# A change to a kernel

A Trainium2 kernel in raw Bass. Each change is traced through the code before it is run; then its result is given, and at the end why.

## The inputs

From the reference program:

~~~python
kernel_name = 'mk_adaln_d1_jaxref_r8_9ca452'
_drawn_inputs = setup_inputs
def setup_inputs(seed: int=0):
    np.random.seed(seed)
    _w = jnp.asarray
    def _L0_attn_setup():
        import jax, jax.numpy as jnp
        import numpy as np
        B, T, C, H = (2, 256, 128, 16)
        D_K = C // H
        key = jax.random.key(seed)
        kx, kq, kk, kv, ko = jax.random.split(key, 5)
        std_qkv = (2.0 / (C + H * D_K)) ** 0.5
        std_o = (2.0 / (H * D_K + C)) ** 0.5
        return {'x': jax.random.normal(kx, (B, T, C), dtype=jnp.float32), 'Q': jax.random.normal(kq, (C, H, D_K), dtype=jnp.float32) * std_qkv, 'K': jax.random.normal(kk, (C, H, D_K), dtype=jnp.float32) * std_qkv, 'V': jax.random.normal(kv, (C, H, D_K), dtype=jnp.float32) * std_qkv, 'O': jax.random.normal(ko, (H * D_K, C), dtype=jnp.float32) * std_o}
    _L0_attn_in = _L0_attn_setup()
    def _L0_ffn_setup():
        import jax, jax.numpy as jnp
        import numpy as np
        E = 8
        K = 2
        CAP_FACTOR = 1.0
        key = jax.random.key(seed)
        ks = jax.random.split(key, 5)
        B, T, C, H = (4, 256, 128, 512)
        x = jax.random.normal(ks[0], (B, T, C), dtype=jnp.float32)
        Wr = jax.random.normal(ks[1], (C, E), dtype=jnp.float32) * 0.02
        br = jnp.zeros((E,), jnp.float32)
        W1 = jax.random.normal(ks[2], (E, C, H), dtype=jnp.float32) * 0.02
        b1 = jnp.zeros((E, H), jnp.float32)
        W2 = jax.random.normal(ks[3], (E, H, C), dtype=jnp.float32) * 0.02
        b2 = jnp.zeros((E, C), jnp.float32)
        return {'x': x, 'Wr': Wr, 'br': br, 'W1': W1, 'b1': b1, 'W2': W2, 'b2': b2}
    _L0_ffn_in = _L0_ffn_setup()
    _L0_c = _w((lambda *s: np.random.randn(*s).astype(np.float32) * 0.05)(8, 128))
    _L0_wmod = _w((lambda *s: np.random.randn(*s).astype(np.float32) * 0.05)(128, 6 * 128) * 128 ** (-0.5))
    _d = {'L0_attn_x': _L0_attn_in['x'], 'L0_attn_Q': _L0_attn_in['Q'], 'L0_attn_K': _L0_attn_in['K'], 'L0_attn_V': _L0_attn_in['V'], 'L0_attn_O': _L0_attn_in['O'], 'L0_ffn_Wr': _L0_ffn_in['Wr'], 'L0_ffn_br': _L0_ffn_in['br'], 'L0_ffn_W1': _L0_ffn_in['W1'], 'L0_ffn_b1': _L0_ffn_in['b1'], 'L0_ffn_W2': _L0_ffn_in['W2'], 'L0_ffn_b2': _L0_ffn_in['b2'], 'L0_c': _L0_c, 'L0_wmod': _L0_wmod}
    _x0 = _d['L0_attn_x']
    _d['L0_attn_x'] = jax.random.normal(jax.random.fold_in(jax.random.key(seed), 1), (8, 512, 128), dtype=_x0.dtype)
    del _x0
    return _d
def setup_inputs(seed=0):
    import zlib
    import numpy as np
    out = dict(_drawn_inputs(seed))
    spreads = {'L0_ffn_br': (0.0, 0.498), 'L0_ffn_b1': (0.0, 0.8), 'L0_ffn_b2': (0.0, 0.588)}
    factors = {'L0_ffn_Wr': 4.224, 'L0_ffn_W1': 7.452, 'L0_ffn_W2': 6.787}
    for name, (base, spread) in spreads.items():
        noise = np.random.default_rng([zlib.crc32(name.encode()), seed]).standard_normal(out[name].shape)
        drawn = base * np.exp(spread * noise) if base else spread * noise
        out[name] = jnp.asarray(drawn.astype(out[name].dtype))
    for name, factor in factors.items():
        out[name] = (out[name] * factor).astype(out[name].dtype)
    return out
~~~

## The kernel

This version passes the check below. Parts that the changes do not touch are left out, as marked.

~~~python
from contextlib import ExitStack
import concourse.bass as bass
from concourse import mybir
F32 = mybir.dt.float32
BF16 = mybir.dt.bfloat16
U32 = mybir.dt.uint32
ALU = mybir.AluOpType
ACT = mybir.ActivationFunctionType
AX = mybir.AxisListType
P = 128
B, T, C, H = 8, 512, 128, 16
D = C // H
NT = T // P
N = B * T
E = 8
FF = 512
NF = FF // P
CAP = N * 2 // E
ROW = C + 2
FAR = 1.0e6
NEG = -3.0e38
EPS = 1e-5
SCALE = float(D) ** 0.5
HALVES = 2
HH = H // HALVES
ORDER = [0, 2, 4, 6, 1, 3, 5, 7]
PARTS = 3
QROWS = PARTS * D
SROWS = 96
MROW = 96
UNITS = ([(0, p, 1) for p in range(8)] + [(1, p, 1) for p in range(8)]
         + [(2, p, 2) for p in range(0, 8, 2)] + [(3, p, 4) for p in range(0, 8, 4)])
UH = len(UNITS)
UB = HALVES * UH
GROUPS = [range(0, 4), range(4, 8), range(8, 12), range(12, 16), range(16, 20), range(20, 22)]
GB = HALVES * len(GROUPS)
AT = {7: 0, 11: 1, 15: 2, 19: 3, 1: 4, 3: 5}
SRING = 3
PRING = UH // 2
def width(kind):
    return T - P * kind
def group_of(u):
    return [n for n, g in enumerate(GROUPS) if u in g][0]
def sbank(s):
    return s % SRING if s < UB - UB % SRING else s - (UB - UB % SRING)
def sbank_before(s):
    for back in range(1, UB):
        if sbank((s - back) % UB) == sbank(s):
            return (1, s - back + UB) if s < back else (0, s - back)
def adaln_moe_kernel(nc, x, wq, wk, wv, wo, wr, br, w1, b1, w2, b2, cT, wmod, out):
    ctx = ExitStack()
    with ctx:
        def sb(name, shape, dt=F32):
            return ctx.enter_context(nc.sbuf_tensor(name, shape, dt))
        def sem(name):
            return ctx.enter_context(nc.semaphore(name))
        qd = nc.dram_tensor("q_parts_dram", [QROWS, H, T], BF16).ap()
        kd = nc.dram_tensor("k_parts_dram", [5 * D, H, T], BF16).ap()
        modd = nc.dram_tensor("mod_dram", [B, 4 * C], F32).ap()
        slots = nc.dram_tensor("slots_dram", [E * CAP, ROW], F32).ap()
        picks = nc.dram_tensor("picks_dram", [2 * N, C], F32).ap()
# ... lines 62 to 114 left out
        on = sb("on", [P, NT, C])
        oT = sb("oT", [P, T])
        wo_ga = sb("wo_ga", [P, C])
        h2 = sb("h2", [P, NT, C])
        rows = sb("rows", [P, 2, 2, NT, ROW])
        h2T = sb("h2T", [P, T])
        lg = sb("lg", [P, NT, E])
# ... lines 122 to 138 left out
        over = sb("over", [P, 2, NT])
        index = sb("index", [P, 2, 2, NT], U32)
        qf = qrows[:, :, :, :].rearrange("p a h t -> p (a h t)").bitcast(F32)
        kf = krows[:, :, :, :].rearrange("p a h t -> p (a h t)").bitcast(F32)
        hid = qf[:, 0:2 * NF * T].rearrange("p (a k t) -> p a k t", a=2, k=NF)
        slotT = qf[:, 4096:4096 + 2 * T].rearrange("p (a t) -> p a t", a=2)
        ysum = qf[:, 5120:5120 + T].rearrange("p (j c) -> p j c", j=NT)
        yout = qf[:, 5632:5632 + 2 * T].rearrange("p (a j c) -> p a j c", a=2, j=NT)
        two = kf.rearrange("p (b k j c) -> p b k j c", b=B, k=2, j=NT)
        slotin = qf[:, 6656:6656 + 2 * NT * ROW].rearrange("p (a j c) -> p a j c", a=2, j=NT)
        gate = sb("gate", [P, 4, NT])
        dest = sb("dest", [P, 4, NT], U32)
        ps = ctx.enter_context(nc.psum_tensor("ps", [P, 8, T], F32))
        SB_, TB, OB, M0, M1 = 0, SRING, 5, 6, 7
        m1b = ps[:, M1, :].bitcast(BF16)
        names = """x0_in x_in wqkv_in wo_in mod_w_in route_w_in b_in prefilled mod_stored modB_in
        c_exp c_one c_rec c_silu modT_mm modrow_mm mod_T mod_row mod_sgn mod_sgn1 mod_abs mod_max mod_out
        consts ident0 consts_b carry0 clear0 clear1 cleared0 cleared1 vclear vones
        s1_sum s1_cen s1_var s1_v s1_rstd s1_norm s1_tr h1_ready
        q_mm k_mm v_mm v_copied q1 q2 q3 qr k1 k2 k3 kr v_placed
        qk_stored half0_loaded half1_loaded
        scored maxed n1 nr n2 nr2 n3 m_tr m_copied mrow0_in mrow1_in
        shifted expd masked pved o_copied o_tr o_rec o_norm oT_tr oT_copied proj_mm wo_ga x1_done
        s2_sum s2_cen s2_var s2_v s2_rstd s2_norm h2_a h2_b rows_a rows_b h2T_tr h2T_copied logit_mm
        r_log r_top1 r_eq1 r_pick1 r_best1 r_hot1 r_log2 r_top2 r_eq2 r_pick2 r_best2 r_hot2 r_sel
        g_gap g_exp g_den g_one g_two id_set rank_mm r_rank r_carry r_slot r_prod r_prod2 r_myrank r_myslot
        r_over r_index scattered id_next table_in
        w_in0 w_in1 slot_in0 slot_in1 slot_tr slot_T hid_mm hid_done y_mm y_add y_done gate_done dest_done picked0 picked1
        two_sum two_gb x2_done out_done""".split()
        S = {n: sem(n) for n in names}
        two_in = [sem(f"two_in{b}") for b in range(B)]
        block = ctx.enter_context(nc.Block())
        def begun(b):
            return not isinstance(b, int) or 0 <= b < B
        def earlier(b, back=1):
            return not isinstance(b, int) or b >= back
        def timeline(eng, step):
            for t in range(-2, B + 2):
                step(t, t % 2)
        @block.sync
        def _(sp):
            sp.dma_start(xall[:, 0], x[0].rearrange("(j p) c -> p j c", p=P)).then_inc(S["x0_in"], 16)
            sp.dma_start(cT_sb[:, :], cT).then_inc(S["mod_w_in"], 16)
            sp.dma_start(wmod_sb, wmod).then_inc(S["mod_w_in"], 16)
            sp.dma_start(wq_sb[:, :], wq).then_inc(S["wqkv_in"], 16)
            sp.dma_start(wk_sb[:, :], wk).then_inc(S["wqkv_in"], 16)
            sp.dma_start(wv_sb[:, :], wv).then_inc(S["wqkv_in"], 16)
            sp.dma_start(xall[:, 1:B], x[1:B].rearrange("b (j p) c -> p b j c", p=P)).then_inc(S["x_in"], 16)
            sp.dma_start(wo_sb[:, :], wo).then_inc(S["wo_in"], 16)
            sp.dma_start(wr_sb[:, :], wr).then_inc(S["route_w_in"], 16)
            sp.dma_start(br_sb[:, :], br.partition_broadcast(P)).then_inc(S["route_w_in"], 16)
            sp.dma_start(b1_sb[:, :], b1).then_inc(S["b_in"], 16)
            sp.dma_start(b2_sb[:, :, :], b2.partition_broadcast(P)).then_inc(S["b_in"], 16)
# ... lines 192 to 200 left out
            def prefill(t):
                if t == 0:
                    sp.dma_start(slots.rearrange("(p n) c -> p n c", p=P),
                                 empty[:, None, :].to_broadcast([P, E * CAP // P, ROW])).then_inc(S["prefilled"], 16)
                if t == 1:
                    sp.dma_start(picks.rearrange("(p n m) c -> p n (m c)", p=P, m=T // C),
                                 zeros[:, None, :].to_broadcast([P, 2 * N // P // 4, T])).then_inc(S["prefilled"], 16)
            def load_rows(b, par, half):
                heads = slice(half * HH, (half + 1) * HH)
                done = S["half0_loaded" if half == 0 else "half1_loaded"]
                for j in range(PARTS):
                    r = slice(j * QROWS, (j + 1) * QROWS)
                    sp.dma_start(qrows[r, par, heads], qd[:, heads]).then_inc(done, 16)
                    sp.dma_start(krows[r, par, heads], kd[j * D:j * D + QROWS, heads]).then_inc(done, 16)
            def load_maxima(b, par, half):
                heads = slice(half * HH, (half + 1) * HH)
                sp.wait_ge(S["m_copied"], 2 * b + half + 1)
                for i in range(PARTS):
                    sp.dma_start(qrows[MROW + i:MROW + i + 1, par, heads],
                                 mT[i * HH:(i + 1) * HH, half]).then_inc(S[f"mrow{half}_in"], 16)
            def step(t, u):
                prep, att = t + 2, t
                if begun(att):
                    load_maxima(att, u, 1)
                prefill(t)
                if begun(prep):
                    if earlier(prep):
                        sp.wait_ge(S["half0_loaded"], 96 * prep)
                        sp.wait_ge(S["half1_loaded"], 96 * prep)
                    sp.wait_ge(S["q3"], prep + 1)
                    sp.dma_start(qd.rearrange("(a d) h t -> (d h) a t", a=PARTS), qpart[:, :, :])\
                      .then_inc(S["qk_stored"], 16)
                    sp.wait_ge(S["k3"], prep + 1)
                    sp.dma_start(kd[0:QROWS].rearrange("(a d) h t -> (d h) a t", a=PARTS), kpart[:, :, :])\
                      .then_inc(S["qk_stored"], 16)
                    sp.dma_start(kd[QROWS:5 * D].rearrange("(a d) h t -> (d h) a t", a=2), kpart[:, 0:2, :])\
                      .then_inc(S["qk_stored"], 16)
                    sp.wait_ge(S["qk_stored"], 48 * (prep + 1))
                    if not earlier(prep, 2):
                        sp.wait_ge(S[f"clear{u}"], 2)
                    if begun(att):
                        sp.wait_ge(S["shifted"], UB * att + UH)
                    load_rows(prep, u, 0)
                if begun(t + 1):
                    load_maxima(t + 1, 1 - u, 0)
                if begun(prep):
                    if begun(att):
                        sp.wait_ge(S["shifted"], UB * att + UB)
                    load_rows(prep, u, 1)
            timeline(sp, step)
            def load_slots(n, q, e):
                if earlier(n, 2):
                    sp.wait_ge(S["slot_tr"], n - 1)
                    sp.wait_ge(S["dest_done"], n - 1)
                sp.dma_start(slotin[:, q % 2], slots[bass.ds(n * T, T), :].rearrange("(j p) c -> p j c", p=P))\
                  .then_inc(S[f"slot_in{q % 2}"], 16)
            def load_expert(e, par):
                if earlier(e, 2):
                    sp.wait_ge(S["y_mm"], 2 * e - 2)
                sp.dma_start(w1_sb[:, par], w1[e]).then_inc(S[f"w_in{par}"], 16)
                sp.dma_start(w2_sb[:, par], w2[e].rearrange("(k p) c -> p k c", p=P)).then_inc(S[f"w_in{par}"], 16)
            load_expert(0, 0)
            load_expert(1, 1)
            sp.wait_ge(S["scattered"], 16 * 2 * NT * B)
            for n in range(4):
                load_slots(n, n, n // 2)
            with sp.Fori(1, E // 2) as i:
                for q in range(4):
                    if q % 2 == 0:
                        load_expert(2 * i + q // 2, q // 2)
                    load_slots(4 * i + q, q, 2 * i + q // 2)
            for par in range(2):
                sp.wait_ge(S[f"picked{par}"], 16 * NT * E)
            pv = picks.rearrange("(k b j p) c -> b k p j c", k=2, b=B, p=P)
            for b in range(B):
                for k in range(2):
                    sp.dma_start(two[:, b, k], pv[b, k]).then_inc(two_in[b], 16)
            with sp.Fori(0, B) as b:
                sp.wait_ge(S["x2_done"], b + 1)
                sp.dma_start(out[b].rearrange("(j p) c -> p j c", p=P), xall[:, b]).then_inc(S["out_done"], 16)
            sp.wait_ge(S["out_done"], 16 * B)
        @block.tensor
        def _(pe):
            mm = nc.tensor.matmul
            pe.wait_ge(S["mod_w_in"], 32)
            pe.wait_ge(S["c_silu"], 1)
            for j in range(2):
                last = mm(ps[:, M0, j * B:(j + 1) * B], wmod_sb[:, j * C:(j + 1) * C], csilu[:, :],
                          start=True, stop=True)
            last.then_inc(S["modT_mm"], 1)
# ... lines 291 to 296 left out
            def prepare(b, u, s):
                if s == 13:
                    pe.wait_ge(S["s1_norm"], NT * (b + 1))
                    if begun(b - 2):
                        pe.wait_ge(S["m_copied"], 2 * b - 2)
                    elif earlier(b):
                        pe.wait_ge(S["v_copied"], b)
                    for j in range(NT):
# ... lines 305 to 318 left out
            def maxima_T(b, half):
                pe.wait_ge(S["n3"], 2 * b + half + 1)
                for j in range(NT):
                    last = nc.tensor.transpose(m1b[0:PARTS * HH, j * P:(j + 1) * P],
                                               mparts[:, half, j].rearrange("p a h -> p (a h)"), identb[:, :])
                last.then_inc(S["m_tr"], 1)
            def score(b, u, s):
# ... lines 326 to 334 left out
                for i in range(nh):
                    h = half * HH + pos + i
                    mm(bank[:, i * w:(i + 1) * w], qrows[0:SROWS, u, h, qb * P:(qb + 1) * P],
                       krows[0:SROWS, u, h, 0:w], start=(i == 0), stop=False, skip_group_check=True)
                diag = bank[:, 0:nh * w].rearrange("p (n w) -> p n w", n=nh)[:, :, qb * P:w]
                mm(diag, identb[:, :], mask[:, 0:nh, :], start=False, stop=True,
                   skip_group_check=True).then_inc(S["scored"], 1)
            def shifted(b, u, s):
# ... lines 343 to 356 left out
            def values(b, u, half, g):
# ... lines 358 to 363 left out
                for v in GROUPS[g]:
                    kind, pos, nh = UNITS[v]
                    w = width(kind)
                    for i in range(nh):
                        grp, slt = (pos + i) % 4, (pos + i) // 4
                        head = half * HH + ORDER[pos + i]
                        last = mm(ps[32 * grp:32 * grp + 32, OB, kind * P:T], vpad[:, u, kind, head, :],
                                  prob[:, (half * UH + v) % PRING, i * w:(i + 1) * w],
                                  start=(kind == 0 and slt == 0), stop=(kind == 3 and slt == 1),
                                  skip_group_check=True)
                last.then_inc(S["pved"], 1)
            def sums_T(b, half):
                pe.wait_ge(S["o_copied"], 2 * b + half + 1)
                for j in range(NT):
                    last = nc.tensor.transpose(ps[:, M0, j * P:(j + 1) * P], oS[:, half, j * P:(j + 1) * P],
                                               ident[:, :])
                last.then_inc(S["o_tr"], 1)
# ... lines 381 to 400 left out
            def route(b, u, s):
                if s == 1:
                    pe.wait_ge(S["h2_b"], b + 1)
                    if begun(b + 1):
                        pe.wait_ge(S["o_norm"], 4 * b + 6)
                    for j in range(NT):
                        last = nc.tensor.transpose(ps[:, M0, j * P:(j + 1) * P], rows[:, u, 0, j, 0:C],
                                                   ident[:, :])
                    last.then_inc(S["h2T_tr"], 1)
                if s == 4:
                    if not earlier(b):
                        pe.wait_ge(S["route_w_in"], 32)
                    pe.wait_ge(S["h2T_copied"], b + 1)
                    for j in range(NT):
                        last = mm(ps[:, M0, j * E:(j + 1) * E], h2T[:, j * P:(j + 1) * P], wr_sb[:, :],
                                  start=True, stop=True)
                    last.then_inc(S["logit_mm"], 1)
                if s == 16:
                    pe.wait_ge(S["r_sel"], b + 1)
                    pe.wait_ge(S["r_log"], b + 1)
                    if begun(b + 1):
                        pe.wait_ge(S["oT_copied"], b + 2)
                    for j in range(NT + 1):
                        reg = ps[:, M0, j * E:(j + 1) * E]
                        for k in range(j):
                            last = mm(reg, onesb[:, :], sel[:, k, :], start=(k == 0), stop=(j == NT and k == j - 1))
                        if j < NT:
                            last = mm(reg, upper[:, :], sel[:, j, :], start=(j == 0), stop=True)
                    last.then_inc(S["rank_mm"], 1)
            def step(t, u):
                for s in range(UB):
                    if begun(t + 2):
                        prepare(t + 2, u, s)
                    if begun(t - 1):
                        output(t - 1, 1 - u, s)
                    if begun(t - 2):
                        route(t - 2, u, s)
                    if s == 9 and begun(t):
                        pe.wait_ge(S["m_copied"], 2 * t + 1)
                        maxima_T(t, 1)
                    if s == 30 and begun(t):
                        if begun(t - 1):
                            pe.wait_ge(S["x1_done"], t)
                        sums_T(t, 0)
                    if s == 31 and begun(t + 1):
                        if begun(t + 2):
                            pe.wait_ge(S["v_copied"], t + 3)
                        else:
                            pe.wait_ge(S["m_copied"], 2 * t + 2)
                        maxima_T(t + 1, 0)
                    if begun(t + 1):
                        score(t + 1, 1 - u, s)
                    if begun(t):
                        shifted(t, u, s)
                    half, v = divmod(s, UH)
                    if v in AT:
                        g = AT[v]
                        if g < 4 and begun(t):
                            values(t, u, half, g)
                        if g >= 4 and half == 1 and begun(t):
                            values(t, u, 0, g)
                        if g >= 4 and half == 0 and begun(t - 1):
                            values(t - 1, 1 - u, 1, g)
            timeline(pe, step)
            def up(n, q, pair):
                if q % 2 == 0:
                    pe.wait_ge(S[f"w_in{q // 2}"], 32 * (pair + 1))
                pe.wait_ge(S["slot_T"], n + 1)
                for k in range(NF):
                    if earlier(n):
                        pe.wait_ge(S["hid_done"], NF * (n - 1) + k + 1)
                    mm(ps[:, k, :], w1_sb[:, q // 2, k * P:(k + 1) * P], slotT[:, q % 2, :],
                       start=True, stop=True).then_inc(S["hid_mm"], 1)
            def slots_T(n, q, e):
                pe.wait_ge(S[f"slot_in{q % 2}"], 16 * (e + 1))
                if earlier(n):
                    pe.wait_ge(S["slot_T"], n)
                for j in range(NT):
                    last = nc.tensor.transpose(ps[:, 6, j * P:(j + 1) * P], slotin[:, q % 2, j, 0:C], ident[:, :])
                last.then_inc(S["slot_tr"], 1)
            def down(n, q, e):
                pe.wait_ge(S["hid_done"], NF * (n + 1))
                if earlier(n, 2):
                    pe.wait_ge(S["y_add"], n - 1)
                for j in range(NT):
                    for k in range(NF):
                        last = mm(ps[:, 4 + q % 2, j * P:(j + 1) * P], hid[:, q % 2, k, j * P:(j + 1) * P],
                                  w2_sb[:, q // 2, k, :], start=(k == 0), stop=(k == NF - 1))
                last.then_inc(S["y_mm"], 1)
# ... lines 490 to 512 left out
        def _(act):
            fn = nc.scalar.activation
            act.wait_ge(S["mod_w_in"], 32)
            fn(csig[:, :], cT_sb[:, :], ACT.Exp, scale=-1.0).then_inc(S["c_exp"], 1)
            act.wait_ge(S["modrow_mm"], 1)
            fn(mrow, ps[0:B, M1, :], ACT.Copy).then_inc(S["mod_row"], 1)
            act.wait_ge(S["mod_T"], 2)
            def prepare(b, u, s):
                if s == 3:
# ... lines 522 to 525 left out
                    for j in range(NT):
                        fn(l1q[:, j, :], l1[:, j, :], ACT.Square, accum_out=l1s[:, 1, j:j + 1]).then_inc(S["s1_var"], 1)
                if s == 10:
                    act.wait_ge(S["s1_rstd"], b + 1)
                    for j in range(NT):
                        fn(l1[:, j, :], l1[:, j, :], ACT.Copy, scale=l1s[:, 3, j:j + 1]).then_inc(S["s1_norm"], 1)
                if s == 14:
                    act.wait_ge(S["s1_tr"], b + 1)
                    fn(h1T[:, :], ps[:, M1, :], ACT.Identity, bias=saT[:, bass.ds(b, 1)],
                       scale=caT[:, bass.ds(b, 1)]).then_inc(S["h1_ready"], 1)
                for (z, z32, part, s1) in (("q", q32, qpart, 17), ("k", k32, kpart, 21)):
                    if s == s1:
                        act.wait_ge(S[z + "_mm"], b + 1)
                        if earlier(b):
                            act.wait_ge(S["qk_stored"], 48 * b)
                        fn(part[:, 0, :], ps[:, M1, :], ACT.Copy).then_inc(S[z + "1"], 1)
                    if s == s1 + 3:
                        act.wait_ge(S[z + "r"], b + 1)
                        if earlier(b):
                            act.wait_ge(S["qk_stored"], 48 * b)
                        fn(part[:, 1, :], z32[:, :], ACT.Copy).then_inc(S[z + "2"], 1)
                if s == 25:
                    act.wait_ge(S["v_mm"], b + 1)
                    if earlier(b):
                        act.wait_ge(S["v_placed"], b)
                    fn(vtmp[:, :, :], ps[:, M1, :].rearrange("p (j c) -> p j c", j=NT), ACT.Copy)\
                        .then_inc(S["v_copied"], 1)
            def copy_maxima(b, half):
                act.wait_ge(S["m_tr"], 2 * b + half + 1)
                if earlier(b):
                    act.wait_ge(S[f"mrow{half}_in"], 48 * b)
                fn(mT[:, half, :], m1b[0:PARTS * HH, 0:T], ACT.Copy).then_inc(S["m_copied"], 1)
            def exps(b, u, s):
                half, (kind, pos, nh) = s // UH, UNITS[s % UH]
                w = nh * width(kind)
                if s == 0 and not earlier(b):
                    act.wait_ge(S["mod_stored"], 16)
                act.wait_ge(S["shifted"], UB * b + s + 1)
                v = s - PRING
                if v >= 0:
                    act.wait_ge(S["pved"], GB * b + len(GROUPS) * (v // UH) + group_of(v % UH) + 1)
                elif earlier(b):
                    act.wait_ge(S["pved"], GB * (b - 1) + len(GROUPS) + group_of((v + UB) % UH) + 1)
                fn(prob[:, s % PRING, 0:w], ps[:, TB + s % 2, 0:w], ACT.Exp, scale=SCALE)\
                    .then_inc(S["expd"], 1)
            def copy_sums(b, half):
                act.wait_ge(S["pved"], GB * b + len(GROUPS) * (half + 1))
                if earlier(b):
                    act.wait_ge(S["o_tr"], 2 * b + half - 1)
                fn(oS[:, half, :], ps[:, OB, :], ACT.Copy).then_inc(S["o_copied"], 1)
            def output(b, u, s):
                if s == 5:
                    copy_sums(b, 1)
                if s == 15:
                    act.wait_ge(S["oT_tr"], b + 1)
                    if earlier(b):
                        act.wait_ge(S["proj_mm"], b)
                    fn(oT[:, :], ps[:, M0, :], ACT.Copy).then_inc(S["oT_copied"], 1)
                if s == 28:
                    act.wait_ge(S["s2_cen"], b + 1)
                    if earlier(b):
                        act.wait_ge(S["s2_v"], b)
                        act.wait_ge(S["s2_var"], NT * b)
                    for j in range(NT):
                        fn(l2q[:, j, :], l2[:, j, :], ACT.Square, accum_out=l2s[:, 1, j:j + 1]).then_inc(S["s2_var"], 1)
                if s == 35:
                    act.wait_ge(S["s2_rstd"], b + 1)
                    for j in range(NT):
                        fn(l2[:, j, :], l2[:, j, :], ACT.Copy, scale=l2s[:, 3, j:j + 1]).then_inc(S["s2_norm"], 1)
                if s == 41:
                    act.wait_ge(S["h2_b"], b + 1)
                    if earlier(b, 2):
                        act.wait_ge(S["scattered"], 16 * 2 * NT * (b - 1))
                    fn(rows[:, u, 1, :, 0:C], rows[:, u, 0, :, 0:C], ACT.Copy).then_inc(S["rows_b"], 1)
            def route(b, u, s):
                if s == 2:
                    act.wait_ge(S["h2T_tr"], b + 1)
                    if earlier(b):
                        act.wait_ge(S["logit_mm"], b)
                    fn(h2T[:, :], ps[:, M0, :], ACT.Copy).then_inc(S["h2T_copied"], 1)
                if s == 13:
                    act.wait_ge(S["g_gap"], b + 1)
                    if earlier(b):
                        act.wait_ge(S["g_two"], b)
                    fn(gexp[:, :], gap[:, :], ACT.Exp).then_inc(S["g_exp"], 1)
            def step(t, u):
                for s in range(UB):
                    if begun(t + 2):
                        prepare(t + 2, u, s)
                    if begun(t - 1):
                        output(t - 1, 1 - u, s)
                    if begun(t - 2):
                        route(t - 2, u, s)
                    if s == 10 and begun(t):
                        copy_maxima(t, 1)
                    if s == 27 and begun(t):
                        copy_sums(t, 0)
                    if s == 32 and begun(t + 1):
                        copy_maxima(t + 1, 0)
                    if begun(t):
                        exps(t, u, s)
            timeline(act, step)
            act.wait_ge(S["g_two"], B)
            fn(gexp[:, 0:1], gexp[:, 0:1], ACT.Gelu).then_inc(S["table_in"], 1)
            def gelu(n, q, e):
                if not earlier(n):
                    act.wait_ge(S["b_in"], 32)
                if earlier(n, 2):
                    act.wait_ge(S["y_mm"], n - 1)
                for k in range(NF):
                    act.wait_ge(S["hid_mm"], NF * n + k + 1)
                    fn(hid[:, q % 2, k, :], ps[:, k, :], ACT.Gelu,
                       bias=b1_sb[:, bass.ds(NF * e + k, 1)]).then_inc(S["hid_done"], 1)
            for n in range(2 * E):
                gelu(n, n % 4, n // 2)
        @block.vector
        def _(dve):
            tt, ts, red = nc.vector.tensor_tensor, nc.vector.tensor_scalar, nc.vector.tensor_reduce
            stt, cp = nc.vector.scalar_tensor_tensor, nc.vector.tensor_copy
            def clear(z):
                nc.vector.memset(qrows[64:P, z].bitcast(U32), 0).then_inc(S[f"clear{z}"], 1)
# ... lines 647 to 673 left out
            def prepare(b, u, s):
                if s == 0:
                    if isinstance(b, int) and b < 2:
                        dve.wait_ge(S["x_in" if b else "x0_in"], 16)
                    if earlier(b):
                        dve.wait_ge(S["s1_cen"], b)
# ... lines 680 to 692 left out
            def maximum(b, s):
                half, (kind, pos, nh) = s // UH, UNITS[s % UH]
                w = width(kind)
                dve.wait_ge(S["scored"], UB * b + s + 1)
                if s % UH == 0 and earlier(b):
                    dve.wait_ge(S["nr"], 2 * b + half - 1)
                red(negmax[:, half, NT - 1 - kind, pos:pos + nh],
                    ps[:, SB_ + sbank(s), 0:nh * w].rearrange("p (n w) -> p n w", n=nh),
                    AX.X, ALU.max, negate=True).then_inc(S["maxed"], 1)
            def split_maxima(b, half, n):
                z = 2 * b + half
                def part(i):
                    return mparts[:, half, :, i, :]
# ... lines 706 to 719 left out
            def normalise(b, half, n):
                z = 2 * b + half
                sums = ps[:, M0, :].rearrange("p (x c) -> p x c", c=32)
                if n == 0:
# ... lines 724 to 726 left out
                    nc.vector.reciprocal(rsum[:, half], sums[:, :, D:2 * D + 2:D + 1]).then_inc(S["o_rec"], 1)
                else:
                    dve.wait_ge(S["o_rec"], z + 1)
                    if earlier(b):
# ... lines 731 to 755 left out
            def over_experts(v):
                return v.unsqueeze(2).to_broadcast([P, NT, E])
            def over_tiles(v):
                return v.unsqueeze(1).to_broadcast([P, NT, E])
            def route(b, u, s):
# ... lines 761 to 766 left out
                for k, (s0, src) in enumerate((((8, 8, 9, 9, 10), lg), ((11, 11, 12, 12, 13), lg2))):
                    z = str(k + 1)
                    prev = "r_log" if k == 0 else "r_log2"
                    if s == s0[0]:
                        dve.wait_ge(S[prev], b + 1)
# ... lines 772 to 782 left out
                        dve.wait_ge(S["r_pick" + z], b + 1)
                        red(best[:, :], pick[:, :, :], AX.X, ALU.max).then_inc(S["r_best" + z], 1)
                    if s == s0[4]:
                        dve.wait_ge(S["r_best" + z], b + 1)
                        if earlier(b):
                            dve.wait_ge(S["r_prod2"], b)
                        tt(hot[:, k], over_tiles(erev[:, :]), over_experts(best[:, :]), ALU.is_equal)\
                            .then_inc(S["r_hot" + z], 1)
                if s == 10:
                    dve.wait_ge(S["r_hot1"], b + 1)
                    stt(lg2[:, :, :], hot[:, 0], NEG, lg[:, :, :], ALU.mult, ALU.add).then_inc(S["r_log2"], 1)
                if s == 12:
                    dve.wait_ge(S["r_top2"], b + 1)
                    if earlier(b):
                        dve.wait_ge(S["g_exp"], b)
                    tt(gap[:, :], top[:, 1, :], top[:, 0, :], ALU.subtract).then_inc(S["g_gap"], 1)
                if s == 13:
                    dve.wait_ge(S["r_hot2"], b + 1)
                    if earlier(b):
                        dve.wait_ge(S["rank_mm"], b)
                    tt(sel[:, :, :], hot[:, 0], hot[:, 1], ALU.add).then_inc(S["r_sel"], 1)
                if s == 15:
                    dve.wait_ge(S["g_exp"], b + 1)
                    ts(gden[:, :], gexp[:, :], 1.0, None, ALU.add).then_inc(S["g_den"], 1)
                if s == 16:
                    dve.wait_ge(S["g_den"], b + 1)
                    if earlier(b):
                        dve.wait_ge(S["scattered"], 16 * 2 * NT * b)
                    nc.vector.reciprocal(rows[:, u, 0, :, C], gden[:, :]).then_inc(S["g_one"], 1)
                if s == 17:
                    dve.wait_ge(S["g_one"], b + 1)
                    tt(rows[:, u, 1, :, C], gexp[:, :], rows[:, u, 0, :, C], ALU.mult).then_inc(S["g_two"], 1)
                if s == 18:
                    dve.wait_ge(S["rank_mm"], b + 1)
                    if earlier(b):
                        dve.wait_ge(S["r_prod"], b)
                        dve.wait_ge(S["r_carry"], b)
                    tt(rank[:, :, :], ps[:, M0, 0:NT * E].rearrange("p (j e) -> p j e", j=NT),
                       over_tiles(carry[:, :]), ALU.add).then_inc(S["r_rank"], 1)
                    dve.wait_ge(S["r_rank"], b + 1)
                    tt(carry[:, :], ps[:, M0, NT * E:(NT + 1) * E], carry[:, :], ALU.add)\
                        .then_inc(S["r_carry"], 1)
                if s == 19:
                    dve.wait_ge(S["r_rank"], b + 1)
                    if earlier(b):
                        dve.wait_ge(S["r_prod2"], b)
                    tt(slot[:, :, :], rank[:, :, :], over_tiles(eoff[:, :]), ALU.add).then_inc(S["r_slot"], 1)
                if s == 19:
                    if earlier(b):
                        dve.wait_ge(S["r_myrank"], b)
                        dve.wait_ge(S["r_myslot"], b)
                    dve.wait_ge(S["r_hot2"], b + 1)
                    for k in range(2):
                        last = tt(prod[:, k], hot[:, k], rank[:, :, :], ALU.mult)
                    last.then_inc(S["r_prod"], 1)
                if s == 20:
                    dve.wait_ge(S["r_slot"], b + 1)
                    for k in range(2):
                        last = tt(prod2[:, k], hot[:, k], slot[:, :, :], ALU.mult)
                    last.then_inc(S["r_prod2"], 1)
                if s == 21:
                    dve.wait_ge(S["r_prod"], b + 1)
                    if earlier(b):
                        dve.wait_ge(S["r_over"], b)
                    red(myrank[:, :, :], prod[:, :, :, :], AX.X, ALU.add).then_inc(S["r_myrank"], 1)
                if s == 22:
                    dve.wait_ge(S["r_prod2"], b + 1)
                    if earlier(b):
                        dve.wait_ge(S["r_index"], b)
                    red(myslot[:, :, :], prod2[:, :, :, :], AX.X, ALU.add).then_inc(S["r_myslot"], 1)
                if s == 23:
                    dve.wait_ge(S["r_myrank"], b + 1)
                    ts(over[:, :, :], myrank[:, :, :], float(CAP), FAR, ALU.is_ge, ALU.mult).then_inc(S["r_over"], 1)
                if s == 24:
                    dve.wait_ge(S["r_over"], b + 1)
                    dve.wait_ge(S["r_myslot"], b + 1)
                    if earlier(b):
                        dve.wait_ge(S["scattered"], 16 * 2 * NT * b)
                    tt(index[:, u], myslot[:, :, :], over[:, :, :], ALU.add).then_inc(S["r_index"], 1)
            def step(t, u):
                for s in range(UB):
                    if t == -2 and s == 4:
                        modulation_rows()
                    if t == -2 and s == 26:
                        clear(1)
                    if s < 4 and begun(t):
                        split_maxima(t, 1, s)
                    if 23 <= s < 27 and begun(t + 1):
                        split_maxima(t + 1, 0, s - 23)
                    if begun(t + 2):
                        prepare(t + 2, u, s)
                    if begun(t - 2):
                        route(t - 2, u, s)
                    if begun(t - 1):
                        output(t - 1, 1 - u, s)
                    if s in (32, 33, 35) and begun(t):
                        normalise(t, 0, (32, 33, 35).index(s))
                    if begun(t + 1):
                        maximum(t + 1, s)
            timeline(dve, step)
            def slots_copy(n, q, e):
                dve.wait_ge(S["slot_tr"], n + 1)
                if earlier(n, 2):
                    dve.wait_ge(S["hid_mm"], NF * (n - 1))
                cp(slotT[:, q % 2, :], ps[:, 6, :]).then_inc(S["slot_T"], 1)
                if earlier(n, 4):
                    dve.wait_ge(S[f"picked{q % 2}"], 16 * NT * (e - 1))
                    dve.wait_ge(S["y_done"], n - 3)
                cp(gate[:, q, :], slotin[:, q % 2, :, C]).then_inc(S["gate_done"], 1)
                cp(dest[:, q, :], slotin[:, q % 2, :, C + 1]).then_inc(S["dest_done"], 1)
            def finish(n, q, e):
                dve.wait_ge(S["y_mm"], n + 1)
                if earlier(n):
                    dve.wait_ge(S["y_done"], n)
                tt(ysum, ps[:, 4 + q % 2, :].rearrange("p (j c) -> p j c", j=NT),
                   b2_sb[:, bass.ds(e, 1), :].to_broadcast([P, NT, C]), ALU.add).then_inc(S["y_add"], 1)
                dve.wait_ge(S["y_add"], n + 1)
                dve.wait_ge(S["gate_done"], n + 1)
                if earlier(n, 2):
                    dve.wait_ge(S[f"picked{q % 2}"], 16 * NT * e)
                tt(yout[:, q % 2], ysum, gate[:, q, :].unsqueeze(2).to_broadcast([P, NT, C]), ALU.mult)\
                    .then_inc(S["y_done"], 1)
# ... lines 905 to 925 left out
        def _(pool):
# ... lines 927 to 950 left out
            nc.gpsimd.iota(tokid[:, :, :], [[N, 2], [P, NT]], base=0, channel_multiplier=1,
                           allow_small_or_imprecise_dtypes=True).then_inc(S["id_next"], 1)
            def clear(z):
                ms(krows[:, z].bitcast(U32), 0).then_inc(S[f"clear{z}"], 1)
            def clear_values():
                ms(vpad[:, :, :, :, :], 0.0).then_inc(S["vclear"], 1)
                pool.wait_ge(S["vclear"], 1)
                vslot = vpad[:, :, :, :, :].rearrange("p a j (x i) c -> p (a j x) i c", i=2)
                for i in range(2):
                    ms(vslot[:, :, i, (D + 1) * i + D], 1.0).then_inc(S["vones"], 1)
# ... lines 961 to 975 left out
            def gate_projection(b):
                if earlier(b):
                    pool.wait_ge(S["proj_mm"], b)
                else:
                    pool.wait_ge(S["wo_in"], 16)
                    pool.wait_ge(S["modB_in"], 16)
                tt(wo_ga[:, :], wo_sb[:, :], modB[:, b, 0:C], ALU.mult).then_inc(S["wo_ga"], 1)
            def place_values(b, par):
                if not earlier(b):
                    pool.wait_ge(S["vones"], 2)
                pool.wait_ge(S["v_copied"], b + 1)
                if earlier(b, 2):
                    pool.wait_ge(S["pved"], GB * (b - 1))
                dst = vpad[:, par].rearrange("p j (x i) c -> p (j x) i c", i=2)
                src = vtmp[:, :, :].rearrange("p j (x i d) -> p (j x) i d", i=2, d=D)
                for i in range(2):
                    last = nc.gpsimd.tensor_copy(dst[:, :, i, (D + 1) * i:(D + 1) * i + D], src[:, :, i, :])
                last.then_inc(S["v_placed"], 1)
            def causal(b, s):
                kind, pos, nh = UNITS[s % UH]
                w = width(kind)
                pool.wait_ge(S["expd"], UB * b + s + 1)
                blk = prob[:, s % PRING, 0:nh * w].rearrange("p (n w) -> p n w", n=nh)[:, :, 0:P]
                sel_(out=blk, in_=blk, compare_op=ALU.is_ge, fill=0.0, base=0,
                     pattern=[[0, nh], [1, P]], channel_multiplier=-1).then_inc(S["masked"], 1)
            def output(b, u, s):
                if s == 30:
                    pool.wait_ge(S["s2_var"], NT * (b + 1))
                    ts(l2s[:, 2, :], l2s[:, 1, :], 1.0 / C, EPS, ALU.mult, ALU.add).then_inc(S["s2_v"], 1)
                if s == 31:
                    pool.wait_ge(S["s2_v"], b + 1)
                    if earlier(b):
                        pool.wait_ge(S["s2_norm"], NT * b)
                    tt(l2s[:, 3, :], l2s[:, 2, :], vhalf[:, :], ALU.pow).then_inc(S["s2_rstd"], 1)
                if s == 37:
                    pool.wait_ge(S["s2_norm"], NT * (b + 1))
                    if earlier(b):
                        pool.wait_ge(S["h2_b"], b)
                    tt(h2[:, :, :], l2[:, :, :], modB[:, bass.ds(b, 1), 2 * C:3 * C].to_broadcast([P, NT, C]),
                       ALU.mult).then_inc(S["h2_a"], 1)
                if s == 39:
                    pool.wait_ge(S["h2_a"], b + 1)
                    if earlier(b, 2):
                        pool.wait_ge(S["scattered"], 16 * 2 * NT * (b - 1))
                        pool.wait_ge(S["h2T_tr"], b)
                        pool.wait_ge(S["rows_b"], b)
                    tt(rows[:, u, 0, :, 0:C], h2[:, :, :],
                       modB[:, bass.ds(b, 1), C:2 * C].to_broadcast([P, NT, C]), ALU.add).then_inc(S["h2_b"], 1)
            def route(b, u, s):
                if s == 12:
                    pool.wait_ge(S["id_next"], b + 1)
                    if earlier(b):
                        pool.wait_ge(S["scattered"], 16 * 2 * NT * b)
                    nc.gpsimd.tensor_copy(rows[:, u, :, :, C + 1], tokid[:, :, :]).then_inc(S["id_set"], 1)
                if s == 14:
                    pool.wait_ge(S["id_set"], b + 1)
                    ts(tokid[:, :, :], tokid[:, :, :], float(T), None, ALU.add).then_inc(S["id_next"], 1)
                if s == 26:
                    pool.wait_ge(S["r_index"], b + 1)
                    pool.wait_ge(S["g_two"], b + 1)
                    pool.wait_ge(S["rows_b"], b + 1)
                    pool.wait_ge(S["prefilled"], 32)
            def scatter(b, u, n):
                k, j = divmod(n, NT)
                if n == 0:
                    pool.wait_ge(S["id_set"], b + 1)
                pool.indirect_dma_start(slots, bass.IndirectOffsetOnAxis(index[:, u, k, j:j + 1], 0),
                                        rows[:, u, k, j, :], None, bounds_check=E * CAP - 1,
                                        oob_is_err=False).then_inc(S["scattered"], 16)
            def step(t, u):
                for s in range(UB):
                    if t == -2 and s == 26:
                        clear(1)
                    if s == 4 and begun(t + 1):
                        place_values(t + 1, 1 - u)
                    if s == 24 and begun(t):
                        gate_projection(t)
                    if begun(t + 2):
                        prepare(t + 2, u, s)
                    if begun(t - 1):
                        output(t - 1, 1 - u, s)
                    if begun(t - 2):
                        route(t - 2, u, s)
                    if begun(t):
                        causal(t, s)
                    if begun(t - 2):
                        for n in range(2 * NT):
                            if s == (26 + 2 * n if t < B else 41):
                                scatter(t - 2, u, n)
            clear(0)
            clear_values()
            timeline(pool, step)
            def send(n, q):
                pool.wait_ge(S["y_done"], n + 1)
                for j in range(NT):
                    pool.indirect_dma_start(picks, bass.IndirectOffsetOnAxis(dest[:, q, j:j + 1], 0),
                                            yout[:, q % 2, j, :], None, bounds_check=2 * N - 1,
                                            oob_is_err=False).then_inc(S[f"picked{q % 2}"], 16)
            for n in range(2 * E):
                send(n, n % 4)
            with pool.Fori(0, B) as b:
                pool.wait_ge(S["two_gb"], b + 1)
                tt(xall[:, b], xall[:, b], two[:, b, 0], ALU.add).then_inc(S["x2_done"], 1)
def kernel(L0_attn_x, L0_attn_Q, L0_attn_K, L0_attn_V, L0_attn_O, L0_ffn_Wr, L0_ffn_br, L0_ffn_W1,
           L0_ffn_b1, L0_ffn_W2, L0_ffn_b2, L0_c, L0_wmod):
    import numpy as np
    import concourse.bacc as bacc
    from concourse.bass_utils import run_bass_kernel_spmd
    heads = [half * HH + h for half in range(HALVES) for h in ORDER]
    def by_position(w):
        return np.asarray(w)[:, heads, :].transpose(0, 2, 1).reshape(C, C)
    arrays = {
        "x": L0_attn_x,
        "wq": by_position(L0_attn_Q),
        "wk": by_position(L0_attn_K),
        "wv": np.asarray(L0_attn_V).reshape(C, C),
# ... lines 1092 to 1101 left out
    arrays = {"in_" + n: np.ascontiguousarray(a) for n, a in arrays.items()}
    nc = bacc.Bacc("TRN2", target_bir_lowering=False, num_devices=1)
    aps = [nc.dram_tensor(n, a.shape, mybir.dt.from_np(a.dtype), kind="ExternalInput").ap()
           for n, a in arrays.items()]
    out = nc.dram_tensor("out_0", (B, T, C), F32, kind="ExternalOutput").ap()
# ... lines 1107 to 1110 left out
~~~

## The check

Each version is built for the chip and then run in the instruction-level simulator with its race detector on. The run must end, and the outputs must be finite and agree with the reference within bounds. A version can fail by a data race, a semaphore race, a deadlock, NaN or inf, wrong values, a read of memory that it has not written, or a refusal by the build. The simulator fills memory that was never written with NaN and refuses most reads of bytes that still belong to an earlier tile. The race detector takes semaphore waits and drains, with what follows from them, as order. Queue order serves between TensorE's matmuls and transposes, except in the row-tile case below; on another engine it does not order a compute instruction's write after an earlier compute instruction's read, whatever the distance. It also counts as data races, when nothing orders them, two engines on one PSUM bank and 32-partition quadrant, reads included; two matmuls from different row tiles of one tiling mode into one bank and quadrant; and two Pool instructions in which different Q7 cores both read or both write the same 16 partitions, the cores being counted from each operand's start partition. A wait on an engine's compute instruction covers its earlier compute instructions. Most reads of SBUF or PSUM bytes last written under another tensor's name are refused, padding included.

## Change 1, to the kernel above

~~~diff
--- before.py
+++ after.py
@@ -592,17 +592,17 @@
                     act.wait_ge(S["s2_rstd"], b + 1)
                     for j in range(NT):
                         fn(l2[:, j, :], l2[:, j, :], ACT.Copy, scale=l2s[:, 3, j:j + 1]).then_inc(S["s2_norm"], 1)
-                if s == 41:
+            def route(b, u, s):
+                if s == 2:
+                    act.wait_ge(S["h2T_tr"], b + 1)
+                    if earlier(b):
+                        act.wait_ge(S["logit_mm"], b)
+                    fn(h2T[:, :], ps[:, M0, :], ACT.Copy).then_inc(S["h2T_copied"], 1)
+                if s == 4:
                     act.wait_ge(S["h2_b"], b + 1)
                     if earlier(b, 2):
                         act.wait_ge(S["scattered"], 16 * 2 * NT * (b - 1))
                     fn(rows[:, u, 1, :, 0:C], rows[:, u, 0, :, 0:C], ACT.Copy).then_inc(S["rows_b"], 1)
-            def route(b, u, s):
-                if s == 2:
-                    act.wait_ge(S["h2T_tr"], b + 1)
-                    if earlier(b):
-                        act.wait_ge(S["logit_mm"], b)
-                    fn(h2T[:, :], ps[:, M0, :], ACT.Copy).then_inc(S["h2T_copied"], 1)
                 if s == 13:
                     act.wait_ge(S["g_gap"], b + 1)
                     if earlier(b):
@@ -806,8 +806,8 @@
                     ts(gden[:, :], gexp[:, :], 1.0, None, ALU.add).then_inc(S["g_den"], 1)
                 if s == 16:
                     dve.wait_ge(S["g_den"], b + 1)
-                    if earlier(b):
-                        dve.wait_ge(S["scattered"], 16 * 2 * NT * b)
+                    if earlier(b, 2):
+                        dve.wait_ge(S["scattered"], 16 * 2 * NT * (b - 1))
                     nc.vector.reciprocal(rows[:, u, 0, :, C], gden[:, :]).then_inc(S["g_one"], 1)
                 if s == 17:
                     dve.wait_ge(S["g_one"], b + 1)
@@ -856,8 +856,8 @@
                 if s == 24:
                     dve.wait_ge(S["r_over"], b + 1)
                     dve.wait_ge(S["r_myslot"], b + 1)
-                    if earlier(b):
-                        dve.wait_ge(S["scattered"], 16 * 2 * NT * b)
+                    if earlier(b, 2):
+                        dve.wait_ge(S["scattered"], 16 * 2 * NT * (b - 1))
                     tt(index[:, u], myslot[:, :, :], over[:, :, :], ALU.add).then_inc(S["r_index"], 1)
             def step(t, u):
                 for s in range(UB):
@@ -1024,8 +1024,8 @@
             def route(b, u, s):
                 if s == 12:
                     pool.wait_ge(S["id_next"], b + 1)
-                    if earlier(b):
-                        pool.wait_ge(S["scattered"], 16 * 2 * NT * b)
+                    if earlier(b, 2):
+                        pool.wait_ge(S["scattered"], 16 * 2 * NT * (b - 1))
                     nc.gpsimd.tensor_copy(rows[:, u, :, :, C + 1], tokid[:, :, :]).then_inc(S["id_set"], 1)
                 if s == 14:
                     pool.wait_ge(S["id_set"], b + 1)
@@ -1058,10 +1058,14 @@
                         route(t - 2, u, s)
                     if begun(t):
                         causal(t, s)
-                    if begun(t - 2):
-                        for n in range(2 * NT):
-                            if s == (26 + 2 * n if t < B else 41):
+                    for n in range(2 * NT):
+                        if t < B:
+                            if s == 4 * n + 26 and begun(t - 2):
                                 scatter(t - 2, u, n)
+                        elif s == 41:
+                            scatter(t - 2, u, n)
+                        if s == 4 * n - 18 and begun(t - 3) and t <= B:
+                            scatter(t - 3, 1 - u, n)
             clear(0)
             clear_values()
             timeline(pool, step)
~~~

### Trace

1. The diff, hunk by hunk.
   - ACT: the copy `rows[:, u, 0] -> rows[:, u, 1]` (`rows_b`) leaves `output` at s=41 and enters `route` at s=4. Its waits on `h2_b` and `scattered` travel with it.
   - DVE `route` s=16 (`rows[:, u, 0, :, C]`): the wait on `scattered` goes from 128·b for b≥1 to 128·(b-1) for b≥2.
   - DVE `route` s=24 (`index[:, u]`): the same relaxation.
   - Pool `route` s=12 (`rows[:, u, :, :, C + 1]`): the same relaxation.
   - Pool `step`: the eight scatters of an item are spread over two steps. They read `rows` and `index` and add 16 each to `scattered`.

2. Constants: 8+8+4+2 units give UH=22 and UB=44, and t runs from -2 to 9. One item's scatters add 16·2·4=128.

3. Is every scatter issued exactly once? For t<8, `s == 4 * n + 26` gives n=0..4 at s=26, 30, 34, 38, 42; n=5 would need s=46, which does not exist. `s == 4 * n - 18` gives n=5, 6, 7 at s=2, 6, 10, and n=4 gives -2, never met. Item 0 has n=0..4 in step 2 and n=5..7 in step 3. Item 5 has n=0..4 in step 7 and n=5..7 in step 8, admitted by `t <= B`. Items 6 and 7 have all eight at s=41 of steps 8 and 9. The total is 64 scatters, 1024, which is what SP waits for. Parity `1 - u` for item t-3 is right. Coverage holds.

4. Does the moved ACT copy starve anything or read early? Item b=t-2 is copied in step t at s=4 and waits `h2_b >= b+1`, met by Pool's step t-1 at s=39. Pool's `route` at s=26 waits `rows_b >= b+1`, which now comes from the same step at s=4. Pool's `output` at s=39 for item t-1 waits `rows_b >= t-1`, supplied by item t-2's copy in step t. ACT's `h2T` copy now stands before it and needs PE's transpose, whose own wait is `h2_b` plus `o_norm`; for the next item, `o_norm` comes from attention work already under way. No cycle appears. Lines of `output`, `prepare` and `normalise` are left out, so this rests on the printed ones.

5. Can a `scattered` wait lack enough issued DMAs? Pool s=39 in step t needs 128·(t-2), items 0..t-3. The last three scatters of item t-3 are issued at s=2, 6, 10 of that same step, so they are in the queue. Pool s=12 needs 128·(t-3), less than that. In step 8, s=39 needs 768, items 0..5, all issued by s=10. No hang from these.

6. Do the relaxed thresholds name the right buffer? `rows[:, u]` and `index[:, u]` are doubled, so item b overwrites item b-2. If the count 128·(b-1) truly meant that items 0..b-2 are finished, each write would be safe. Item b-1's scatters read the other half. As thresholds the numbers fit.

7. Does the count mean that? All scatters share one semaphore, so it must be known which DMAs can have added to it when each wait is met. In the earlier version Pool `route` at s=12 waited for 128·b before item b's first scatter at s=26. Item b's scatters therefore could not be in flight while an older one was unfinished, and every wait for 128·k could be met only by items 0..k-1.

8. After the change, step 3 by hand. Already issued in step 2: item 0, n=0..4. Step 3:
   - s=2, 6, 10: item 0, n=5..7; item 0 can give 128 in all.
   - s=12: `route(1)`; `earlier(b, 2)` is false for b=1, so there is no wait on `scattered`.
   - s=26: waits on `r_index`, `g_two`, `rows_b` at 2 and `prefilled`. Behind them DVE at s=16 and s=24 for b=1 does not wait on `scattered` either, and ACT's `rows_b` for b=1 does not.
   - s=26, 30, 34, 38: item 1, n=0..3, up to 64 more.
   - s=39: `output(2)` has `earlier(b, 2)` true and executes `pool.wait_ge(S["scattered"], 16 * 2 * NT * (b - 1))`, a wait for 128.

   Twelve DMAs, up to 192, can be adding toward that 128.

9. Does something order item 0's completions before item 1's? The Trainium skill's DMA page says an SWDGE transfer's 16 engines each post their own +1, that nothing orders DMAs across the engines, and that two DMAs in flight sharing a semaphore can satisfy a wait before the earlier has fully landed. So 128 may consist of, say, 112 from item 0 and 16 from item 1. Queue order on Pool gives issue order, but does not put item 0's increments of `scattered` before item 1's. No `scattered` wait lies between the two groups.

10. Consequence at that point: Pool's `tt(rows[:, u, 0, :, 0:C], ...)` for item 2 writes parity 0 while a scatter of item 0 may still read it. Could another semaphore cover it? The neighbouring waits are `h2_a`, `h2T_tr` and `rows_b`, none raised by a scatter's completion.

11. A middle trip, step 6. Pool s=12, `route(4)`, waits for 384 (items 0..2) with item 3's eight already issued: n=0..4 in step 5, n=5..7 at s=2, 6, 10. ACT's wait at s=4 and DVE's at s=16 and s=24 have the same ambiguity. Pool s=39 waits for 512 with item 4, n=0..3 issued. The fault recurs every item rather than only at the first.

12. Last trip, step 9: `route(7)` waits for 768 while item 6's eight, issued in step 8 at s=41, may be adding. SP's final wait for 1024 is the full total and is sound.

13. Other operands: `rows`, `index` and `tokid` keep shapes, dtypes and engines; no PSUM bank is touched differently except by queue position on ACT. Item t-3's later scatters read `index[:, 1-u]`, while DVE's s=24 of step t writes `index[:, u]`, so they do not overlap. The build has nothing new to refuse.

14. Weighing: coverage, parity and progress close. What stays open is the shared count: in step 3, s=39, the wait for 128 can be met by increments of item 0 or of item 1. The overwrite of `rows` is the data side of the same fault. The wait itself is ambiguous on every schedule and comes before the write to `rows`, so a semaphore race is forecast as the first report, with a data race on `rows` as the lesser possibility.

Verdict before the run: it fails with a semaphore race (chance of passing: 8 in 100).

### Result

The version failed with a semaphore race.

~~~text
SemaphoreRace: Pool (I-8525) waits for semaphore $223 scattered >= 128, which can be met by Pool (I-8332) (incremented it to 16), Pool (I-8345) (incremented it to 32), Pool (I-8359) (incremented it to 48), Pool (I-8373) (incremented it to 64), Pool (I-8386) (incremented it to 80), Pool (I-8397) (incremented it to 96), Pool (I-8417) (incremented it to 112), Pool (I-8428) (incremented it to 128) and also by Pool (I-8386) (incremented it to 80), Pool (I-8397) (incremented it to 96), Pool (I-8417) (incremented it to 112), Pool (I-8428) (incremented it to 128), Pool (I-8480) (incremented it to 144), Pool (I-8493) (incremented it to 160), Pool (I-8507) (incremented it to 176), Pool (I-8521) (incremented it to 192): on hardware the wait may pass after either.
~~~

## Trying a fix

Steps 8 to 10 already found this fault: in step 3 at s=39, I-8525 awaits `scattered` >= 128 while item 0 (I-8332 to I-8428) and item 1 (I-8480 to I-8521) both count. Relaxing Pool's s=12 wait exposed it. Item 1's first scatter needs a wait for 128.

~~~diff
--- before.py
+++ after.py
@@ -1040,4 +1040,6 @@
                 if n == 0:
                     pool.wait_ge(S["id_set"], b + 1)
+                    if earlier(b):
+                        pool.wait_ge(S["scattered"], 16 * 2 * NT * b)
                 pool.indirect_dma_start(slots, bass.IndirectOffsetOnAxis(index[:, u, k, j:j + 1], 0),
                                         rows[:, u, k, j, :], None, bounds_check=E * CAP - 1,
~~~

Item b's increments now follow the full 128·b, so they are ordered after everything that the relaxed waits on ACT, DVE and Pool count. The spread scatters and relaxed writes stay. No hang is expected: item b-1's last scatter is issued by s=10, or at s=41 of step 8 for item 6. Scatters into `slots` also stay ordered between items, which a semaphore per parity would not give. A race in the left-out lines is the remaining risk. Chance of passing: 90 in 100.

The patched version passed the check.

The run confirms that no race, deadlock or wrong value is left in the check; the patched version was not run on a chip. The patch cures the fault and keeps the relaxed writes and the spread scatters, but item b's first scatter no longer overlaps item b-1's unfinished ones. "Relaxing Pool's s=12 wait exposed it" is too narrow: DVE's s=16 or s=24 wait, left as it was, would have sufficed. The try also counts ACT among the relaxed waits, but ACT's wait on `scattered` moved with its copy and kept its threshold.

## Why change 1 failed

A wait for a count is sound when each increment it did not count is ordered after the wait or after the increments it counted. The Trainium skill's DMA page supports this: transfers in flight on one semaphore can fill each other's count. A chip could therefore overwrite `rows` while a scatter still reads it (not run).

Before the change, three waits for `16 * 2 * NT * b` gave that order: Pool's at s=12 by queue order, and DVE's at s=16 and s=24 through `g_two` and `r_index`, for which Pool waits at s=26.

The trace in hindsight. The forecast was right and its cause is the reported one; steps 8 and 9 decided it.

Step 11's "every item" is too wide, and step 12's 768 is no further case: at t=8, s=39, Pool already waits for 768 with only items 0 to 5 issued, so item 6's scatters at s=41 come after that count is full. Step 4 rested partly on left-out lines, as it says.

The result settles that the s=39 wait at t=3 is ambiguous. It does not show the waits of step 11 or the data race on `rows`, which remain likely, not run. The patched version removes both by completing item b-1's scatters before item b's first.

To carry over. When a wait on a shared DMA semaphore is relaxed, list for each remaining wait every transfer that is not ordered after it, leave out those ordered after the transfers that the wait counts, and check that the threshold equals all that the rest can add. Otherwise restore an order, for instance by a wait for the whole earlier count before the next item's first transfer, or give each in-flight buffer its own semaphore.
